# A change to a kernel

A Trainium2 kernel in raw Bass. Each change is traced through the code before it is run; then its result is given, and at the end why.

## The inputs

From the reference program:

~~~python
kernel_name = 'mk_decoder_preln_d1_seqx_r8_ef5d93'
~~~

The reference program's inputs, by name, type and shape:

~~~text
x: float32 [4, 512, 128]
ctx_1024: float32 [4, 77, 128]
L0_attn_Wq: float32 [128, 128]
L0_attn_bq: float32 [128]
L0_attn_Wk: float32 [128, 128]
L0_attn_bk: float32 [128]
L0_attn_Wv: float32 [128, 128]
L0_attn_bv: float32 [128]
L0_attn_Wo: float32 [128, 128]
L0_attn_bo: float32 [128]
L0_attn_rel_key: float32 [256, 8]
L0_xattn_Wq: float32 [128, 128]
L0_xattn_Wk: float32 [128, 128]
L0_xattn_Wv: float32 [128, 128]
L0_xattn_Wp: float32 [128, 128]
L0_xattn_bp: float32 [128]
L0_xattn_ln_g: float32 [8]
L0_xattn_ln_b: float32 [8]
L0_ffn_gate_w: float32 [8, 128]
L0_ffn_lb_bias: float32 [8]
L0_ffn_w1: float32 [8, 128, 128]
L0_ffn_w2: float32 [8, 128, 128]
L0_ffn_cfc: float32 [128, 128]
L0_ffn_cproj: float32 [128, 128]
~~~

## The kernel

This version passes the check below. Parts that the changes do not touch are left out, as marked.

~~~python
from contextlib import ExitStack
import numpy as np
import concourse.bass as bass
from concourse import mybir
F32 = mybir.dt.float32
ALU = mybir.AluOpType
ACT = mybir.ActivationFunctionType
AX_X = mybir.AxisListType.X
B, S, D = 4, 512, 128
H, HD = 16, 8
HQ = 4
M = 77
# ... lines 13 to 15 left out
TB = S // T
# ... lines 17 to 40 left out
def build(nc, x, ctx_in, pack_a, pack_b, rel_base, out):
# ... lines 42 to 45 left out
    with ExitStack() as stack:
        def sb(name, shape):
            return stack.enter_context(nc.sbuf_tensor(name, shape, F32))
        def sem(name):
            return stack.enter_context(nc.semaphore(name))
# ... lines 51 to 53 left out
        cb = {n: pb_sb[:, a:z] for n, (a, z) in cols_b.items()}
        ident = ca["ident"]
        X = sb("X", [128, B * TB, D])
        stage = sb("stage", [128, TB, D])
        xc = sb("xc", [128, TB, D])
        sq = sb("sq", [128, TB, D])
        xnT = sb("xnT", [128, S])
        stat = sb("stat", [128, 6, TB * H])
        qT = sb("qT", [128, B * S])
        k_v = sb("k_v", [128, 2, B * S])
        kT = k_v[:, 0, :]
        V = k_v[:, 1, :].rearrange("p (t h d) -> p t h d", h=H, d=HD)
        V_now = sb("V_now", [128, TB, H, HQ * HD])
# ... lines 67 to 71 left out
        prob = sb("prob", [128, 4, 2, S])
        pt_even = sb("pt_even", [128, 3, H, T])
        pt_odd = sb("pt_odd", [128, 1, H, T])
        pt_diag = sb("pt_diag", [128, 2, H, T])
        pt_full = [pt_even, pt_odd]
        ctx_k = sb("ctx_k", [M, B * D])
        ctx_v = sb("ctx_v", [M, B * D])
        khT = sb("khT", [128, 2, B * M])
        x_qT_early = sb("x_qT", [128, 2, 2, S])
        spaced = sb("spaced", [128, TB, 2, T])
        x_max = sb("x_max", [128, TB * T])
        x_key0 = sb("x_key0", [128, H * M])
        x_key1 = sb("x_key1", [128, H * M])
# ... lines 85 to 88 left out
        spread = spread2[:, 0, :]
        oT = sb("oT", [128, T])
        rec = sb("rec", [128, T])
        prob_flat = prob[:].rearrange("p a b c -> p (a b c)")
        diag_flat = pt_diag[:].rearrange("p a h i -> p (a h i)")
        stage_flat = stage[:].rearrange("p t d -> p (t d)")
        xn_first = [xnT[:], prob_flat[:, 0:S]]
        stat_first = [stat[:, :, b * TB:b * TB + TB] for b in range(B)]
        x_pT = [prob_flat[0:M, i * XG * S:(i + 1) * XG * S].rearrange("p (g i) -> p g i", g=XG) for i in range(2)]
        x_key = [a.rearrange("p (h j) -> p h j", h=H) for a in
                 (x_key0[:], x_key1[:],
                  q_blk.rearrange("p a b c -> p (a b c)")[:, 0:XW], q_rel.rearrange("p a b c -> p (a b c)")[:, 0:XW])]
        odd_flat = pt_odd[:].rearrange("p a h i -> p (a h i)").rearrange("p (f s i) -> p f s i", f=2, s=2)
        x_qT = [x_qT_early[:, 0], x_qT_early[:, 1], odd_flat[:, 0], odd_flat[:, 1]]
        x_o = [diag_flat[:, i * S:(i + 1) * S] for i in range(2)]
        x_oT, x_out = diag_flat[:, 2 * S:3 * S], diag_flat[:, 3 * S:4 * S].rearrange("p (t d) -> p t d", t=TB)
        x_rec = [diag_flat[:, 4 * S + 32 * i:4 * S + 32 * i + 32] for i in range(2)]
        scratch = pt_even[:].rearrange("p a b c -> p (a b c)")
        names, at = {}, 0
        for name, rows, width in (("ctx", M, 512),
                                  ("ctxT", 128, B * M)):
            names[name] = scratch[0:rows, at:at + width]
            at += width
        ctxT = names["ctxT"]
        ctx_sb = names["ctx"].rearrange("p (b d) -> p b d", b=B)
        xn_of = [qT[:, b * S:(b + 1) * S] for b in range(B)]
        RELU = 5
        relu = prob_flat[:, 0:RELU * S].rearrange("p (a b) -> p a b", a=RELU)
        hidden = prob_flat[:, RELU * S:(RELU + 3) * S].rearrange("p (a b) -> p a b", a=3)
        w_all = [a.rearrange("p (e i) -> p e i", e=E) for a in
                 (k_v[:].rearrange("p a b -> p (a b)"), q_both[:].rearrange("p a b c d -> p (a b c d)"))]
        wT = xnT[0:TB * E, 0:T]
# ... lines 121 to 125 left out
        psS = stack.enter_context(nc.psum_tensor("psS", [128, 4, 512], F32))
        psT = stack.enter_context(nc.psum_tensor("psT", [128, 2, 512], F32))
# ... lines 128 to 132 left out
        q_stored, out_stored = sem("q_stored"), sem("out_stored")
        q_rep_loaded = [sem("q_rep_loaded0"), sem("q_rep_loaded1")]
        ctx_loaded = sem("ctx_loaded")
# ... lines 136 to 142 stand in the diff
        bias_added = sem("bias_added")
        transposed = sem("transposed")
        psT_read = [sem("psT_read0"), sem("psT_read1")]
        psT_ready = [sem("psT_ready0"), sem("psT_ready1")]
        q_ready, k_ready = sem("q_ready"), sem("k_ready")
        qT_ready = sem("qT_ready")
        v_ready = sem("v_ready")
        q_blk_ready, q_rel_ready = sem("q_blk_ready"), sem("q_rel_ready")
        scores_ready, max_ready = sem("scores_ready"), sem("max_ready")
        scores_read = sem("scores_read")
        psO_ready, psO_read = sem("psO_ready"), sem("psO_read")
# ... lines 154 to 157 left out
        ctx_k_copied, ctx_v_copied = sem("ctx_k_copied"), sem("ctx_v_copied")
# ... lines 159 to 180 left out
        ONE = 1
# ... lines 182 to 232 left out
        def copies_of(g, u, i):
            blk = ORDER[g % TB]
            js = units(blk)[i]
            bank = psT[:, (first_unit[g, u] + i) % 2, :]
# ... lines 237 to 260 left out
            return KEY_PIECES + PIECES * f + i
        def pieces_of(g, u):
            b, n = divmod(g, TB)
# ... lines 264 to 271 stand in the diff
            def load_tokens(b):
                sp.dma_start(X[:, b * TB:(b + 1) * TB, :], x[b].rearrange("(t p) d -> p t d", p=T)).then_inc(x_loaded[b], 16)
            load_tokens(0)
# ... lines 275 to 287 left out
            def store_queries(b):
                sp.wait_ge(qT_ready, b + 1 + ONE)
                sp.dma_start(q_dram[bass.ds(b, 1), :, T:T + S].rearrange("o p i -> p (o i)"),
                             qT[:, bass.ds(b * S, S)]).then_inc(q_stored, 16)
# ... lines 292 to 338 left out
        def _(pool):
            nc.gpsimd.memset(q_rep[:], 1.0).then_inc(const_ready, 1)
            nc.gpsimd.memset(pt_diag[:], 0.0).then_inc(const_ready, 1)
            def add_bias(b):
                pool.wait_ge(ln_var, b + 1)
                xt = X[:, b * TB:(b + 1) * TB, :]
                nc.gpsimd.tensor_tensor(xt, xt, cb["bo"].unsqueeze(1).to_broadcast([128, TB, D]),
                                        ALU.add).then_inc(bias_added, 1)
# ... lines 347 to 355 left out
            def mask_keys(b):
                nc.gpsimd.tensor_tensor(x_key[b].rearrange("p (s h) j -> p s h j", s=2),
# ... lines 358 to 360 left out
                                        ALU.mult).then_inc(x_key_ready, 1)
            def prepare(f):
                pool.wait_ge(ln_var, B + f + 1)
                xt = X[:, f * TB:(f + 1) * TB, :]
                nc.gpsimd.tensor_tensor(xt, xt, cb["xbp"].unsqueeze(1).to_broadcast([128, TB, D]),
                                        ALU.add).then_inc(bias_added, 1)
            def build_queries(b, first):
                for n, blk in blocks():
# ... lines 369 to 371 left out
                    nc.gpsimd.tensor_tensor(
# ... lines 373 to 375 left out
                        ALU.mult).then_inc(q_blk_ready, 1)
                    pool.wait_ge(q_rep_loaded[slot], (b * 2 + n // 2 + 1) * 16 * 2 * QT)
                    nc.gpsimd.tensor_tensor(
                        q_rel[:, slot].rearrange("p (g i) h -> p g i h", i=QT),
                        q_rep[:, slot].rearrange("p h (g i) -> p g i h", i=QT),
                        ca["query_mask"].unsqueeze(1).unsqueeze(3).to_broadcast([128, T // QT, QT, HH]),
                        ALU.mult).then_inc(q_rel_ready, 1)
                    if first and n == 0:
                        pool.wait_ge(qT_ready, PRO)
                        pool.wait_ge(psO_read, PRO)
                    if first and n == 2:
                        pool.wait_ge(hn_var, 1)
                        root(stat[0:M], TB * H, M)
# ... lines 389 to 414 left out
            pool.wait_ge(const_ready, 2)
            pool.wait_ge(a_loaded, 16)
# ... lines 417 to 423 stand in the diff
            def copy_values(first, end):
                elements = bass.ds((first - 1) % B, end - first)
                nc.gpsimd.memset(V_now[0:M, first:end], 0.0).then_inc(x_v_ready, 1)
                pool.wait_ge(x_v_ready, 3 if first == 0 else 1)
                mine = V_now[0:M, first:end].rearrange("p t (q r) c -> p t q r c", r=2)
                for i in range(2):
                    nc.gpsimd.memset(mine[:, :, :, i, 2 * HD + i:2 * HD + i + 1], 1.0)
                    ins = nc.gpsimd.tensor_copy(
                        mine[:, :, :, i, i * HD:i * HD + HD],
                        ctx_v[:].rearrange("p (t q r d) -> p t q r d", t=B, r=2, d=HD)[:, elements, :, i, :])
                ins.then_inc(x_v_ready, 1)
            root_heads(B - 2)
            pool.wait_ge(ctx_v_copied, 1)
# ... lines 437 to 444 left out
            pool.wait_ge(ln_done, 2 * B)
# ... lines 446 to 450 left out
        def _(act):
            for started in (*psT_read, scores_read):
                act.sem_inc(started, ONE)
            def squares(b):
                st = stat_first[b]
                act.wait_ge(ln_sums, b + 1)
                nc.scalar.activation(st[:, 4, :], st[:, 0, :], ACT.Copy, scale=-1.0 / D).then_inc(ln_means, 1)
                act.wait_ge(ln_means, b + 1)
                for t in range(TB):
                    ins = nc.scalar.activation(sq[:, t, :], X[:, b * TB + t, :], ACT.Square, bias=st[:, 4, t:t + 1],
                                               accum_out=st[:, 1, t:t + 1])
                ins.then_inc(ln_squares, 1)
            def copy_first(b):
                for half in range(2):
                    act.wait_ge(psT_ready[half], b + 1 + ONE)
                    if half == 0 and b > 1:
                        act.wait_ge(psO_ready, b - 1 + ONE)
                    nc.scalar.activation(xn_first[b % 2][:, half * 256:half * 256 + 256], psT[:, half, 0:256],
                                         ACT.Copy).then_inc(psT_read[half], 1)
            def project_k(b):
                act.wait_ge(k_ready, b + 1)
                nc.scalar.activation(kT[:, b * S:(b + 1) * S], psS[:, 1, :], ACT.Identity,
                                     bias=ca["bk"]).then_inc(scores_read, 1)
# ... lines 474 to 478 left out
            project_k(0)
            copy_first(1)
            project_k(1)
            copy_first(2)
            act.wait_ge(c_tr, 1)
# ... lines 484 to 493 stand in the diff
            def copy_units(s):
                g, u = divmod(s, BS)
                blk = ORDER[g % TB]
                for i in range(len(units(blk))):
# ... lines 498 to 503 left out
                    for dst, src in copies_of(g, u, i):
                        ins = nc.scalar.activation(dst, src, ACT.Copy)
                    ins.then_inc(psT_read[k % 2], 1)
            def copy_keys(b):
                act.wait_ge(piece_ready, b + 1)
                nc.scalar.activation(khT[:, :, b * M:b * M + M], psM[:, 256:256 + 2 * M].rearrange("p (s j) -> p s j", s=2),
                                     ACT.Identity, scale=cb["ln_g"], bias=cb["k_b"]).then_inc(piece_read, 1)
            def copy_tokens_half(f, half):
                act.wait_ge(piece_ready, piece_at(f, half) + 1)
                nc.scalar.activation(xnT[:, half * 256:half * 256 + 256], psM[:, 256:512], ACT.Copy).then_inc(piece_read, 1)
            def copy_queries_half(f, half):
                act.wait_ge(piece_ready, piece_at(f, 2 + half) + 1)
                nc.scalar.activation(stage_flat[:, half * 256:half * 256 + 256], psM[:, 256:512],
                                     ACT.Copy).then_inc(piece_read, 1)
            def copy_heads_tile(f, t):
                act.wait_ge(piece_ready, piece_at(f, 4 + t) + 1)
                nc.scalar.activation(x_qT[f][:, :, t * T:t * T + T], psM[:, 256:512].rearrange("p (s i) -> p s i", s=2),
                                     ACT.Identity, scale=cb["ln_g"], bias=cb["q_b"]).then_inc(piece_read, 1)
            def exponentials(s):
# ... lines 523 to 529 left out
                for half in range(2):
                    ins = nc.scalar.activation(prob[:, s % 4, half, 0:wide], psS[:, bank + half, at:at + wide],
# ... lines 532 to 553 left out
            def copy_front(b, bank):
                act.wait_ge(transposed, b + 1)
                nc.scalar.activation(xn_of[b], bank, ACT.Copy).then_inc(xn_copied, 1)
# ... lines 557 to 561 left out
            def copy_weights(b, bank):
# ... lines 563 to 565 left out
                nc.scalar.activation(wT, bank, ACT.Copy).then_inc(wT_copied, 1)
            def copy_heads(f):
                act.wait_ge(x_heads_ready, f - 1)
                nc.scalar.activation(x_qT[f], psT[:], ACT.Identity, scale=cb["ln_g"],
                                     bias=cb["q_b"]).then_inc(x_heads_read, 1)
            def x_exp(n):
# ... lines 572 to 574 left out
                nc.scalar.activation(x_pT[n % 2], psS[0:M], ACT.Exp).then_inc(xs_exp, 1)
            def copy_out(b, i):
# ... lines 577 to 579 left out
                nc.scalar.activation(x_o[i], (psO, psM)[i], ACT.Copy).then_inc(x_o_copied[i], 1)
            def copy_back(b):
# ... lines 582 to 584 left out
                nc.scalar.activation(x_oT, psM[:], ACT.Copy).then_inc(x_back_read, 1)
# ... lines 586 to 592 left out
            for b in range(1, B):
                x_exp(b * HQ)
                copy_out(b - 1, 1)
                if b == 1:
                    act.wait_ge(x_queries_ready, 1)
                    nc.scalar.activation(stage_flat, psO, ACT.Copy).then_inc(x_queries_read, 1)
# ... lines 599 to 615 left out
            def rectify(k):
# ... lines 617 to 620 left out
                nc.scalar.activation(relu[:, k % RELU], psS[:, k % 4, :], ACT.Relu).then_inc(h_relu, 1)
# ... lines 622 to 651 left out
        def _(dve):
            class Chain:
# ... lines 654 to 659 left out
                def link(self, ins):
                    self.n += 1
                    ins.then_inc(vec_step, 1)
                    dve.wait_ge(vec_step, self.base + self.n)
# ... lines 664 to 666 left out
            def refine(st, groups, i):
                dve.wait_ge(seeded, i + 1)
                newton(st, groups, 5, 3)
            def newton(st, groups, old, new):
                var, guess, t = st[:, 2, 0:groups], st[:, old, 0:groups], st[:, 1, 0:groups]
                c.link(v.scalar_tensor_tensor(out=t, in0=var, scalar=-0.5, in1=guess, op0=ALU.mult, op1=ALU.mult))
                c.link(v.tensor_tensor(t, t, guess, ALU.mult))
                c.link(v.scalar_tensor_tensor(out=st[:, new, 0:groups], in0=t, scalar=1.5, in1=guess,
                                              op0=ALU.add, op1=ALU.mult))
            def seed_by_bits(st, groups):
                bits = st[:, 2, 0:groups].bitcast(mybir.dt.int32)
# ... lines 678 to 693 stand in the diff
            def ln_variance():
                ln_square()
                ln_sum()
            def ln_sum():
                c.link(v.reduce_sum(stat[:, 1, 0:TB], sq[:], AX_X))
                v.tensor_scalar(stat[:, 2, 0:TB], stat[:, 1, 0:TB], 1.0 / D, EPS,
                                ALU.mult, ALU.add).then_inc(ln_var, 1)
            def ln_scale(seeds, stage_used=None):
                refine(stat, TB, seeds)
# ... lines 703 to 705 left out
            def ln_multiply():
                v.tensor_tensor(stage[:], xc[:], stat[:, 3, 0:TB].unsqueeze(2).to_broadcast([128, TB, D]),
                                ALU.mult).then_inc(ln_done, 1)
            def layer_norm(b, seeds, stage_used=None):
                ln_centre(b)
# ... lines 711 to 730 stand in the diff
                refine(st, groups, seeds)
                head_multiply(xc_, st, parts)
            def head_multiply(xc_, st, parts):
                dst = spaced[0:parts].rearrange("p t s (g c) -> p (t s g) c", c=32)[:, :, 0:2 * HD]
                v.tensor_tensor(dst.rearrange("p q (r d) -> p q r d", d=HD),
                                xc_.rearrange("p (q r d) -> p q r d", r=2, d=HD),
                                st[:, 3, 0:TB * H].rearrange("p (q r) -> p q r", r=2).unsqueeze(3)
                                .to_broadcast([parts, TB * HH, 2, HD]), ALU.mult).then_inc(hn_done, 1)
            def heads(ap):
                return ap.rearrange("p (g d) -> p g d", d=HD)
            for started in (qT_ready, psO_read, y_added):
                dve.sem_inc(started, ONE)
            def project_q(b):
                dve.wait_ge(q_ready, b + 1)
                v.tensor_scalar(qT[:, b * S:(b + 1) * S], psS[:, 0, :], ca["bq"], SCALE,
                                ALU.add, ALU.mult).then_inc(qT_ready, 1)
            def project_v(b):
                dve.wait_ge(psO_ready, b + 1 + ONE)
                v.tensor_tensor(V[:, b * TB:(b + 1) * TB, :, :].rearrange("p t h d -> p t (h d)"),
                                psO.rearrange("p (t f) -> p t f", t=TB),
                                ca["bv"].unsqueeze(1).to_broadcast([128, TB, D]), ALU.add).then_inc(psO_read, 1)
            xc_flat, sq_flat = (a[:].rearrange("p t d -> p (t d)") for a in (xc, sq))
            def first_sum(b):
                dve.wait_ge(x_loaded[b], 16)
                v.reduce_sum(stat_first[b][:, 0, :], X[:, b * TB:(b + 1) * TB, :], AX_X).then_inc(ln_sums, 1)
            def first_variance(b):
                dve.wait_ge(ln_squares, b + 1)
                v.tensor_scalar(stat_first[b][:, 2, :], stat_first[b][:, 1, :], 1.0 / D, EPS,
                                ALU.mult, ALU.add).then_inc(ln_var, 1)
# ... lines 760 to 765 stand in the diff
                for t in range(TB):
                    ins = v.tensor_scalar(stage[:, t, :], X[:, b * TB + t, :], stat_first[b][:, 4, t:t + 1],
                                          stat_first[b][:, 3, t:t + 1], ALU.add, ALU.mult)
                ins.then_inc(ln_done, 1)
# ... lines 770 to 779 left out
            v.tensor_scalar(rel0[:], ca["rel"][0:HD, :], ca["rel"][0:HD, 0:1], None,
                            ALU.subtract).then_inc(rel0_ready, 1)
# ... lines 782 to 784 left out
            project_v(0)
            project_q(1)
            first_variance(3)
            first_scale(3)
            project_v(1)
# ... lines 790 to 796 stand in the diff
                dve.wait_ge(psO_ready, PRO + k + 1)
                v.tensor_tensor(oT[:], psO[:, 0:T], rec[:], ALU.mult).then_inc(psO_read, 1)
            def add_y(k, tile):
                dve.wait_ge(y_ready, k + 1)
                xt = X[:, bass.ds(tile, 1), :].rearrange("p o d -> p (o d)")
                v.tensor_tensor(xt, psM[:, T:2 * T], xt, ALU.add).then_inc(y_added, 1)
            dve.wait_ge(const_ready, 2)
            c.loop(0, FIRST_LN * B, 0)
            def copy_units(s):
                g, u = divmod(s, BS)
                blk = ORDER[g % TB]
                for i in range(len(units(blk))):
# ... lines 809 to 814 left out
                    for dst, src in copies_of(g, u, i):
                        ins = v.tensor_copy(dst, src)
                    ins.then_inc(psT_read[k % 2], 1)
            def spread_sums(g):
                dve.wait_ge(scores_read, PRO + (g + 1) * BS)
                c.link(v.reciprocal(row_inv[:], row_sum[:, g % 2, :]))
                v.tensor_tensor(spread2[:].rearrange("p r (u i) -> p r u i", i=QG),
                                row_inv[:].rearrange("p (u r) -> p r u", r=2).unsqueeze(3)
                                .to_broadcast([128, 2, BS, QG]),
                                ca["row_query"].unsqueeze(1).unsqueeze(1).to_broadcast([128, 2, BS, QG]),
                                ALU.mult).then_inc(spread_ready, 1)
            def x_max_half(f, j, banks=psT):
# ... lines 827 to 830 left out
                v.tensor_reduce(x_max[:, t * T:t * T + T].rearrange("p (g c) -> p g c", c=XG * HD)
                                [:, 2 * pair:2 * pair + 2, 2 * HD:2 * HD + XG],
                                banks[:, :, 0:XG * M].rearrange("p g (h j) -> p g h j", h=XG),
                                AX_X, ALU.max, negate=True).then_inc(x_probe_read, 1)
            def x_shift(f, bank=psT[:, 1, :]):
                dve.wait_ge(x_shift_ready, f + 1)
                dve.wait_ge(x_probe_ready, probes(f + 1))
                v.tensor_tensor(x_qT[f], bank.unsqueeze(1).to_broadcast([128, 2, S]), x_qT[f],
                                ALU.add).then_inc(x_shift_read, 1)
            def maxima(s):
                bank, at = bank_at(s)
                dve.wait_ge(scores_ready, s + 1)
                v.tensor_reduce(neg_max[:, s % 4], psS[:, bank:bank + 2, 0:read_width(*divmod(s, BS))],
                                AX_X, ALU.max, negate=True).then_inc(max_ready, 1)
            def maxima_of_pair(s):
                bank, at = bank_at(s)
                dve.wait_ge(scores_ready, s + 2)
                v.tensor_reduce(neg_max[:, s % 4:s % 4 + 2, :].rearrange("p s b -> p b s"),
                                psS[:, bank:bank + 2, :].rearrange("p b (s j) -> p b s j", s=2)
                                [:, :, :, 0:read_width(*divmod(s, BS))],
                                AX_X, ALU.max, negate=True).then_inc(max_ready, 1)
            for s in range(ALL_STEPS):
# ... lines 853 to 857 left out
                if g == 2 and u == 0:
                    dve.wait_ge(bias_added, B)
                if g > 1 and u == 0:
# ... lines 861 to 866 stand in the diff
                    maxima_of_pair(s)
                    copy_units(s - 2)
                    copy_units(s - 1)
                if s == KEYS_AT:
                    dve.wait_ge(ctx_k_copied, 1)
                    head_centre(ctx_k[:], xc_flat[0:M], sq_flat[0:M], stat[0:M], M, TB * H)
                if s == KEYS_SCALED:
                    dve.wait_ge(x_max_cleared, 2)
                    head_scale(xc_flat[0:M], stat[0:M], M, TB * H, B)
                b, n = divmod(g, TB)
# ... lines 877 to 883 stand in the diff
                    ln_square()
                if f >= 0 and n == 1 and u == 3:
                    ln_sum()
                if f >= 0 and n == 1 and u == 5:
                    refine(stat, TB, B + 1 + 2 * f)
# ... lines 889 to 901 stand in the diff
                    dve.wait_ge(piece_ready, piece_at(f - 1, 0))
                    head_multiply(xc_flat, stat, 128)
# ... lines 904 to 907 left out
            def front_scale(b):
                refine(stat, TB, 3 * B + b)
# ... lines 910 to 920 left out
            def pairs_of_experts():
                mine = r_z.unsqueeze(2).to_broadcast([128, TB * E, E])
                other = r_z.rearrange("p (t e) -> p t e", t=TB).unsqueeze(2).to_broadcast([128, TB, E, E])
                return mine.rearrange("p (t e) f -> p t e f", t=TB), other
            def route_compare(b, logits):
                dve.wait_ge(g_exp, b + 1)
                v.tensor_tensor(r_z.rearrange("p (t e) -> p t e", t=TB),
                                logits.rearrange("p (t e) -> p t e", t=TB),
                                cb["lb"].unsqueeze(1).to_broadcast([128, TB, E]), ALU.add).then_inc(g_read, 1)
                dve.wait_ge(g_read, b + 1)
                mine4, other = pairs_of_experts()
                c.link(v.tensor_tensor(r_gt.rearrange("p (t e f) -> p t e f", t=TB, e=E), mine4, other, ALU.is_lt))
            def route_ties(b):
                mine4, other = pairs_of_experts()
                c.link(v.tensor_tensor(r_eq.rearrange("p (t e f) -> p t e f", t=TB, e=E), mine4, other, ALU.is_equal))
                before = cb["before"].unsqueeze(1).to_broadcast([128, TB, E * E])
                eq = r_eq.rearrange("p (t f) -> p t f", t=TB)
                c.link(v.tensor_tensor(eq, eq, before, ALU.mult))
# ... lines 939 to 946 left out
            def route_weights(b):
                w3 = r_w.rearrange("p (t e) -> p t e", t=TB)
                c.link(v.reduce_sum(r_sum, w3, AX_X))
                c.link(v.tensor_scalar(r_sum, r_sum, 1e-6, None, ALU.add))
# ... lines 951 to 954 left out
                v.tensor_tensor(r_we.rearrange("p (e t) -> p t e", t=TB), w3,
                                r_inv.unsqueeze(2).to_broadcast([128, TB, E]), ALU.mult).then_inc(we_ready, 1)
            def x_norm(b, i):
# ... lines 958 to 965 left out
                for r in range(2):
                    ins = v.tensor_tensor(
                        x_out[:, :, 64 * i:64 * i + 64].rearrange("p t (g r d) -> p t g r d", r=2, d=HD)[:, :, :, r, :],
                        bank[:, :, r * HD:r * HD + HD].rearrange("p (t g) d -> p t g d", t=TB),
                        rec[:, :, :, r].unsqueeze(3).to_broadcast([128, TB, XG, HD]), ALU.mult)
                ins.then_inc(x_normed[i], 1)
            def x_add(b, y):
                dve.wait_ge(x_y_ready, b + 1)
                dve.wait_ge(bias_added, B + b + 1)
                xt = X[:, b * TB:(b + 1) * TB, :]
                v.tensor_tensor(xt, y.rearrange("p (t d) -> p t d", t=TB), xt, ALU.add).then_inc(x_added, 1)
# ... lines 977 to 980 left out
            refine(stat, TB * H, B + 2 * (B - 1))
            dve.wait_ge(piece_ready, piece_at(2, 0))
            head_multiply(xc_flat, stat, 128)
            finish(BLOCKS - 1)
# ... lines 985 to 991 stand in the diff
            x_max_half(1, 7)
            x_shift(1)
            refine(stat, TB, B - 1 + 2 * B)
            ln_multiply()
            dve.wait_ge(x_tokens_ready, 1)
            v.tensor_copy(xnT[:], psM).then_inc(x_tokens_read, 1)
# ... lines 998 to 1000 left out
            for b in range(1, B):
# ... lines 1002 to 1006 left out
                if b == 3:
                    route(0, psT[:, 0, 0:TB * E])
                    front_scale(1)
                if more:
                    x_max_half(b + 1, 3)
# ... lines 1012 to 1018 stand in the diff
                    head_subtract(stage_flat, xc_flat, stat, 128, TB * H)
                    head_square(xc_flat, sq_flat)
                    head_sum(sq_flat, stat, TB * H)
# ... lines 1022 to 1025 left out
                if b == 1:
                    seed_by_bits(stat, TB * H)
                    newton(stat, TB * H, 5, 3)
                    newton(stat, TB * H, 3, 5)
                if more:
                    x_max_half(b + 1, 6)
                if b == 1:
                    newton(stat, TB * H, 5, 3)
                    dve.wait_ge(x_heads_ready, 1)
                    head_multiply(xc_flat, stat, 128)
# ... lines 1036 to 1047 left out
            route(1, psT[:, 1, 0:TB * E])
            def weigh(k):
# ... lines 1050 to 1055 left out
                v.tensor_tensor(hidden[:, k % 3], relu[:, k % RELU], w_all[b % 2][:, e, :], ALU.mult).then_inc(h_weighed, 1)
            for b in range(B):
# ... lines 1058 to 1060 left out
                for i in range(1, TURNS):
# ... lines 1062 to 1070 left out
                    if b == 0 and i == 8:
                        route_ties(2)
                    if b == 1 and i == 1:
# ... lines 1074 to 1080 stand in the diff
                        ln_square()
                    if b == 1 and i == 5:
                        ln_sum()
# ... lines 1084 to 1095 left out
                xt = X[:, b * TB:(b + 1) * TB, :]
                v.tensor_tensor(xt, psT[:, b % 2, :].rearrange("p (t d) -> p t d", t=TB), xt, ALU.add).then_inc(e_added, 1)
        @block.tensor
        def _(pe):
            mm = nc.tensor.matmul
            for started in (*psT_ready, psO_ready):
                pe.sem_inc(started, ONE)
            def turn_first(b):
                pe.wait_ge(ln_done, b + 1)
                for half in range(2):
                    pe.wait_ge(psT_read[half], b + ONE)
                    for i in range(2):
                        ins = nc.tensor.transpose(psT[:, half, i * T:i * T + T], stage[:, 2 * half + i, :], ident)
                    ins.then_inc(psT_ready[half], 1)
            def project_qk(b):
                for half in range(2):
                    pe.wait_ge(psT_read[half], b + 1 + ONE)
                pe.wait_ge(qT_ready, b + ONE)
                mm(psS[:, 0, :], ca["wq"], xn_first[b % 2], start=True, stop=True).then_inc(q_ready, 1)
                pe.wait_ge(scores_read, b + ONE)
                mm(psS[:, 1, :], ca["wk"], xn_first[b % 2], start=True, stop=True).then_inc(k_ready, 1)
            def project_v(b):
                pe.wait_ge(psO_read, b + ONE)
                for t in range(TB):
                    ins = mm(psO[:, t * D:t * D + D], xn_first[b % 2][:, t * T:t * T + T], ca["wv"], start=True, stop=True)
                ins.then_inc(psO_ready, 1)
            pe.wait_ge(a_loaded, 16)
            turn_first(0)
            project_qk(0)
            turn_first(1)
            project_v(0)
            project_qk(1)
            turn_first(2)
            project_v(1)
            pe.wait_ge(ctx_loaded, 16)
            for b in range(B):
                ins = nc.tensor.transpose(psM[:, b * M:b * M + M], ctx_sb[:, b, :], ident[0:M, 0:M])
            ins.then_inc(c_tr, 1)
# ... lines 1134 to 1148 stand in the diff
                    for quadrant in range(4):
                        val, w = mine[quadrant][n]
                        ins = mm(psO[quadrant * 32:quadrant * 32 + 32, 0:T], val, w,
                                 start=(i == 0 and n == 0), stop=(i == HQ - 1 and n == len(mine[0]) - 1))
                if i == HQ - 1:
                    ins.then_inc(psO_ready, 1)
            def project_o(k, w):
# ... lines 1156 to 1163 stand in the diff
                g, u = divmod(s, BS)
                b, n = divmod(g, TB)
                blk = ORDER[n]
# ... lines 1167 to 1173 left out
                for c in range(QG // QT):
                    q0 = QG * u + QT * c
                    for half in range(2):
                        rows = slice(HALF_ROWS * half, HALF_ROWS * (half + 1))
                        mm(psS[32 * c:32 * c + 32, bank + half, at:at + wide],
                           q_blk[rows, g % 2, q0:q0 + QT, :].rearrange("p i h -> p (i h)"),
                           kT[rows, b * S:b * S + wide], start=True, stop=False)
                for c in range(QG // QT):
# ... lines 1182 to 1184 left out
                    for half in range(2):
                        rows = slice(HALF_ROWS * half, HALF_ROWS * half + QT * HD + QT)
                        ins = mm(psS[32 * c:32 * c + 32, bank + half, at + lo:at + wide],
# ... lines 1188 to 1205 left out
            def attend_block(g, i):
# ... lines 1207 to 1217 left out
                def parts(h):
# ... lines 1219 to 1221 left out
            def sum_rows(k):
                pe.wait_ge(spread_ready, k + 1)
                pe.wait_ge(y_added, k + ONE)
# ... lines 1225 to 1231 left out
            def key_piece(b, g):
                if b == 0:
                    pe.wait_ge(hn_done, 1)
                    pe.wait_ge(y_added, g - 1 + ONE)
# ... lines 1236 to 1241 left out
            def tokens_piece(f, half):
                pe.wait_ge(ln_done, B + f + 1)
# ... lines 1244 to 1247 left out
            def queries_piece(f, half):
                pe.wait_ge(piece_read, piece_at(f, 2 + half))
                for i in range(2):
                    at = (2 * half + i) * T
                    ins = mm(psM[:, 256 + i * D:256 + i * D + D], xnT[:, at:at + T], cb["xwq"], start=True, stop=True)
# ... lines 1253 to 1259 left out
            def probe(to, f, g, t):
                rows = slice(g * XG * HD, (g + 1) * XG * HD)
                for i in range(2):
                    h = HH * i + 2 * g
                    ins = mm(to[:, i * 2 * M:(i + 1) * 2 * M], x_qT[f][rows, i, t * T:t * T + T],
                             x_key[f][rows, h:h + 2, :].rearrange("p h j -> p (h j)"), start=True, stop=True)
                return ins
            def x_probe_half(f, j, banks=psT):
# ... lines 1268 to 1274 left out
            def x_shift_of(f, bank=psT[:, 1, :]):
# ... lines 1276 to 1279 left out
            def early_probe(g, u):
                if u < 2:
                    pe.wait_ge(psO_read, PRO + g - 1)
                    pe.wait_ge(y_added, g - 1 + ONE)
# ... lines 1284 to 1286 left out
                pe.wait_ge(piece_read, pieces_until(g, u + 1))
                x_probe_half(*divmod(EARLY_PROBES.index((g, u)), 2 * TB), psOM)
            for s in range(ALL_STEPS):
# ... lines 1290 to 1295 stand in the diff
                        attend_block(g - 1, u - 2)
                elif u % 2 == 0:
                    scores(s)
# ... lines 1299 to 1313 left out
                for f, i in pieces_of(g, u):
                    if u > 4:
                        pe.wait_ge(rec_copied, g)
                    else:
                        pe.wait_ge(y_added, g - 1 + ONE)
# ... lines 1319 to 1335 left out
            def front_experts(b, to):
                pe.wait_ge(ln_done, 2 * B + b + 1)
# ... lines 1338 to 1417 left out
            pe.wait_ge(ln_done, 2 * B)
            pe.wait_ge(y_added, BLOCKS + ONE)
# ... lines 1420 to 1486 left out
            def up(k):
# ... lines 1488 to 1493 left out
                mm(psS[:, k % 4, :], cb["w1"][:, e * D:e * D + D], xn_of[b], start=True, stop=True).then_inc(h_ready, 1)
# ... lines 1495 to 1572 left out
    before = np.broadcast_to((np.arange(E)[None, :] < np.arange(E)[:, None]).astype(np.float32).reshape(1, -1),
                             (128, E * E))
# ... lines 1575 to 1604 left out
~~~

## The check

Each version is built for the chip and then run in the instruction-level simulator with its race detector on. The run must end, and the outputs must be finite and agree with the reference within bounds. A version can fail by a data race, a semaphore race, a deadlock, NaN or inf, wrong values, a read of memory that it has not written, or a refusal by the build. The simulator fills memory that was never written with NaN and refuses most reads of bytes that still belong to an earlier tile.

## Change 1, to the kernel above

~~~diff
--- before.py
+++ after.py
@@ -136,7 +136,7 @@
         const_ready = sem("const_ready")
         rel0_ready = sem("rel0_ready")
         vec_step = sem("vec_step")
-        ln_sums, ln_means, ln_squares = sem("ln_sums"), sem("ln_means"), sem("ln_squares")
+        ln_sums, ln_means, ln_squares, ln_roots = sem("ln_sums"), sem("ln_means"), sem("ln_squares"), sem("ln_roots")
         ln_var = sem("ln_var")
         seeded = sem("seeded")
         ln_done = sem("ln_done")
@@ -264,8 +264,8 @@
             if b == 0:
                 return []
             return {(1, 6): [(b - 1, 0)], (2, 1): [(b - 1, 1)], (2, 2): [(b - 1, 2)], (2, 3): [(b - 1, 3)],
-                    **({(0, 6): [(b - 2, 4)], (1, 1): [(b - 2, 5)], (1, 2): [(b - 2, 6)], (1, 3): [(b - 2, 7)]}
-                       if b > 1 else {})}.get((n, u), [])
+                    **({(0, 6): [(b - 2, 4)], (1, 0 if b == 2 else 1): [(b - 2, 5)], (1, 1 if b == 2 else 2): [(b - 2, 6)],
+                        (1, 3): [(b - 2, 7)]} if b > 1 else {})}.get((n, u), [])
         block = stack.enter_context(nc.Block())
         @block.sync
         def _(sp):
@@ -417,7 +417,8 @@
             for b in range(B):
                 pool.wait_ge(ln_var, b + 1)
                 root(stat_first[b], TB)
-            pool.wait_ge(ln_done, B)
+            pool.wait_ge(ln_roots, B)
+            pool.wait_ge(qT_ready, 1 + ONE)
             build_queries(0, True)
             for b in range(1, B):
                 build_queries(b, False)
@@ -484,10 +485,10 @@
             nc.scalar.activation(ctxT, psM[:, 0:B * M], ACT.Copy).then_inc(c_copied, 1)
             project_k(2)
             copy_first(3)
+            project_k(3)
             act.wait_ge(c_kv, 1)
-            nc.scalar.activation(ctx_k[:], psS[0:M, 2, :], ACT.Copy).then_inc(ctx_k_copied, 1)
-            nc.scalar.activation(ctx_v[:], psS[0:M, 3, :], ACT.Copy).then_inc(ctx_v_copied, 1)
-            project_k(3)
+            nc.scalar.activation(ctx_k[:], psT[0:M, 0, :], ACT.Copy).then_inc(ctx_k_copied, 1)
+            nc.scalar.activation(ctx_v[:], psT[0:M, 1, :], ACT.Copy).then_inc(ctx_v_copied, 1)
             def copy_inverses(g):
                 act.wait_ge(sums_ready, g + 1)
                 nc.scalar.activation(rec[:], psM[:, 0:T], ACT.Copy).then_inc(rec_copied, 1)
@@ -678,16 +679,15 @@
                 guess = st[:, 5, 0:groups].bitcast(mybir.dt.int32)
                 c.link(v.tensor_scalar(guess, bits, 1, None, ALU.logical_shift_right))
                 c.link(v.tensor_scalar(guess, guess, -1, ROOT_BITS, ALU.mult, ALU.add))
-            def ln_mean(b):
+            def ln_total(b):
                 xt = X[:, bass.ds(b * TB, TB), :]
                 c.link(v.reduce_sum(stat[:, 0, 0:TB], xt, AX_X))
-                c.link(v.tensor_scalar(stat[:, 4, 0:TB], stat[:, 0, 0:TB], 1.0 / D, None, ALU.mult))
             def ln_subtract(b):
                 xt = X[:, bass.ds(b * TB, TB), :]
-                c.link(v.tensor_tensor(xc[:], xt, stat[:, 4, 0:TB].unsqueeze(2).to_broadcast([128, TB, D]),
-                                       ALU.subtract))
+                c.link(v.scalar_tensor_tensor(out=xc[:], in0=stat[:, 0, 0:TB].unsqueeze(2).to_broadcast([128, TB, D]),
+                                              scalar=-1.0 / D, in1=xt, op0=ALU.mult, op1=ALU.add))
             def ln_centre(b):
-                ln_mean(b)
+                ln_total(b)
                 ln_subtract(b)
             def ln_square():
                 c.link(v.tensor_tensor(sq[:], xc[:], xc[:], ALU.mult))
@@ -711,20 +711,22 @@
                 ln_variance()
                 ln_scale(seeds, stage_used)
             def head_centre(src, xc_, sq_, st, parts, groups):
-                head_mean(src, st, groups)
+                head_total(src, st, groups)
                 head_subtract(src, xc_, st, parts, groups)
                 head_square(xc_, sq_)
                 head_sum(sq_, st, groups)
-            def head_mean(src, st, groups):
+            def head_total(src, st, groups):
                 c.link(v.reduce_sum(st[:, 0, 0:groups], heads(src), AX_X))
-                c.link(v.tensor_scalar(st[:, 4, 0:groups], st[:, 0, 0:groups], 1.0 / HD, None, ALU.mult))
             def head_subtract(src, xc_, st, parts, groups):
-                mean = st[:, 4, 0:groups].unsqueeze(2).to_broadcast([parts, groups, HD])
-                c.link(v.tensor_tensor(heads(xc_), heads(src), mean, ALU.subtract))
+                total = st[:, 0, 0:groups].unsqueeze(2).to_broadcast([parts, groups, HD])
+                c.link(v.scalar_tensor_tensor(out=heads(xc_), in0=total, scalar=-1.0 / HD, in1=heads(src),
+                                              op0=ALU.mult, op1=ALU.add))
             def head_square(xc_, sq_):
                 c.link(v.tensor_tensor(sq_, xc_, xc_, ALU.mult))
             def head_sum(sq_, st, groups):
                 c.link(v.reduce_sum(st[:, 1, 0:groups], heads(sq_), AX_X))
+                head_variance(st, groups)
+            def head_variance(st, groups):
                 c.link(v.tensor_scalar(st[:, 2, 0:groups], st[:, 1, 0:groups], 1.0 / HD, EPS, ALU.mult, ALU.add))
                 dve.sem_inc(hn_var, 1)
             def head_scale(xc_, st, parts, groups, seeds):
@@ -760,6 +762,7 @@
             def first_scale(b):
                 dve.wait_ge(ln_var, b + 1)
                 refine(stat_first[b], TB, b)
+                dve.sem_inc(ln_roots, 1)
                 dve.wait_ge(ln_means, b + 1)
                 if b:
                     dve.wait_ge(psT_ready[1], b + ONE)
@@ -790,7 +793,6 @@
             project_q(2)
             project_v(2)
             project_q(3)
-            project_v(3)
             c.done()
             def finish(k):
                 dve.wait_ge(rec_copied, k + 1)
@@ -861,6 +863,8 @@
                     add_y(g - 2, tile_of(g - 2))
                 if not in_pair(g, u):
                     maxima(s)
+                    if s == 1:
+                        project_v(B - 1)
                     if s >= 2:
                         copy_units(s - 2)
                 elif u % 2 == 0:
@@ -877,7 +881,7 @@
                 f = b - 1
                 if f >= 0 and n == 1 and u == 0:
                     dve.wait_ge(y_added, (f + 1) * TB + ONE)
-                    ln_mean(f)
+                    ln_total(f)
                 if f >= 0 and n == 1 and u == 1:
                     ln_subtract(f)
                 if f >= 0 and n == 1 and u == 2:
@@ -889,13 +893,15 @@
                     ln_multiply()
                 if f >= 0 and n == 2 and u == 4:
                     dve.wait_ge(piece_read, piece_at(f, 3) + 1)
-                    head_mean(stage_flat, stat, TB * H)
+                    head_total(stage_flat, stat, TB * H)
                 if f >= 0 and n == 2 and u == 5:
                     head_subtract(stage_flat, xc_flat, stat, 128, TB * H)
                 if f >= 0 and n == 2 and u == 6:
                     head_square(xc_flat, sq_flat)
                 if f >= 0 and n == 2 and u == 7:
-                    head_sum(sq_flat, stat, TB * H)
+                    c.link(v.reduce_sum(stat[:, 1, 0:TB * H], heads(sq_flat), AX_X))
+                if f >= 0 and n == 3 and u == 1:
+                    head_variance(stat, TB * H)
                 if f >= 1 and n == 0 and u == 4:
                     refine(stat, TB * H, B + 2 * f)
                 if f >= 1 and n == 0 and u == 5:
@@ -985,7 +991,7 @@
             add_y(BLOCKS - 1, tile_of(BLOCKS - 1))
             dve.wait_ge(y_added, BLOCKS + ONE)
             x_max_half(1, 5)
-            ln_mean(B - 1)
+            ln_total(B - 1)
             ln_subtract(B - 1)
             x_max_half(1, 6)
             ln_variance()
@@ -1012,7 +1018,7 @@
                 x_norm(b - 1, 1)
                 if b == 1:
                     dve.wait_ge(x_queries_read, 1)
-                    head_mean(stage_flat, stat, TB * H)
+                    head_total(stage_flat, stat, TB * H)
                 if more:
                     x_max_half(b + 1, 4)
                 if b == 1:
@@ -1074,7 +1080,7 @@
                         route_weights(2)
                     if b == 1 and i == 2:
                         dve.wait_ge(x_added, B)
-                        ln_mean(3)
+                        ln_total(3)
                     if b == 1 and i == 3:
                         ln_subtract(3)
                     if b == 1 and i == 4:
@@ -1134,15 +1140,14 @@
             project_qk(2)
             turn_first(3)
             project_v(2)
+            project_qk(3)
             pe.wait_ge(c_copied, 1)
             pe.wait_ge(b_loaded, 16)
             for b in range(B):
-                mm(psS[0:M, 2, b * D:b * D + D], ctxT[:, b * M:b * M + M], cb["xwk"], start=True, stop=True)
+                mm(psT[0:M, 0, b * D:b * D + D], ctxT[:, b * M:b * M + M], cb["xwk"], start=True, stop=True)
             for b in range(B):
-                ins = mm(psS[0:M, 3, b * D:b * D + D], ctxT[:, b * M:b * M + M], cb["xwv"], start=True, stop=True)
+                ins = mm(psT[0:M, 1, b * D:b * D + D], ctxT[:, b * M:b * M + M], cb["xwv"], start=True, stop=True)
             ins.then_inc(c_kv, 1)
-            project_qk(3)
-            project_v(3)
             def attend(i, parts):
                 mine = [parts(quadrant * HQ + i) for quadrant in range(4)]
                 for n in range(len(mine[0])):
@@ -1156,8 +1161,6 @@
                 pe.wait_ge(psO_read, PRO + k + 1)
                 mm(psM[:, T:2 * T], oT[:], w, start=True, stop=True).then_inc(y_ready, 1)
             pe.wait_ge(rel_loaded, 16 * 2 * QT)
-            pe.wait_ge(ctx_k_copied, 1)
-            pe.wait_ge(ctx_v_copied, 1)
             pe.wait_ge(qT_ready, PRO)
             pe.wait_ge(scores_read, PRO)
             def scores(s):
@@ -1290,6 +1293,11 @@
                 g, u = divmod(s, BS)
                 if not in_pair(g, u):
                     scores(s)
+                    if s == 1:
+                        project_v(B - 1)
+                    if s == 2:
+                        pe.wait_ge(ctx_k_copied, 1)
+                        pe.wait_ge(ctx_v_copied, 1)
                     if s >= 2:
                         transpose_weights(s - 2)
                     if g and 2 <= u <= 5:
~~~

### Trace

1. The diff, hunk by hunk.
 - A semaphore `ln_roots` is added.
 - `pieces_of`: for b == 2, pieces 5 and 6 move to (1,0) and (1,1).
 - Pool waits on `ln_roots` B and `qT_ready` 1+ONE instead of `ln_done` B.
 - ACT: `project_k(3)` goes ahead of the context copies, which now read psT banks 0 and 1.
 - DVE: `ln_mean` becomes `ln_total`, and the subtract becomes a `scalar_tensor_tensor`. The head forms change alike. `head_variance` is split off, at n 3, u 1.
 - `first_scale` increments `ln_roots`.
 - DVE `project_v(3)` moves to s == 1.
 - PE: `project_qk(3)` goes first, the context products go to psT, `project_v(B - 1)` runs after scores(1), and the two ctx waits move to s == 2.

2. Semaphore `ln_roots`. `refine` ends in `newton`, whose three instructions are all `c.link`, each waited on. `dve.sem_inc(ln_roots, 1)` follows completed writes. Four calls give 4, which meets `pool.wait_ge(ln_roots, B)`. Each `first_scale` first waits `ln_var` b+1 and `seeded`, and Pool's `root` calls precede its `ln_roots` wait. There is no cycle.

3. Does Pool's `build_queries(0, True)` read qT too early? `project_q(0)` raises `qT_ready` from ONE to ONE+1 = 2, exactly the new wait. Block (0, n=0) reads batch 0's columns, which are complete. Before n=1 it still waits on `qT_ready` PRO and `psO_read` PRO.

4. Do those waits deadlock now that DVE's `project_v(3)` sits in the loop? DVE reaches it after maxima(0) and maxima(1), which need scores(0) and scores(1). Those are g=0 scores and need the q_blk and q_rel of n=0, which Pool issues before its PRO waits. PE then issues `project_v(3)`, which waits `psO_read` 3+ONE = 4, given by DVE's `project_v(2)`. DVE waits `psO_ready` 3+1+ONE = 5, given by PE. The chain completes, provided `in_pair(0,1)` is false. That definition is left out.

5. Context products in psT. PE's `project_qk(3)` waits `psT_read[half]` >= 5 on both banks, after `copy_first(3)`. The products into psT follow it on the same queue, so both banks are free. `c_kv` rises on the last product, and the Trainium skill's TensorE page has matmuls complete in program order. ACT then reads `psT[0:M, 0, :]` and `psT[0:M, 1, :]`. Four products of 128 columns fill all 512 columns. Each `start=True` clears bits but not data, so the disjoint columns survive.

6. The next psT write is `transpose_weights(0)` at s == 2, directly after the new waits on `ctx_k_copied` and `ctx_v_copied`. The early probes write psOM, not psT. This closes if s == 2 is unpaired.

7. Does the prologue cycle with the new ACT order? PE's `project_qk(3)` waits `scores_read` 4, given by ACT `project_k(2)`, and `qT_ready` 4, given by DVE `project_q(2)`. `copy_first(3)` waits `psO_ready` 3, from V(0) and V(1). ctxT is copied before `project_k(2)`. It finishes.

8. The new subtract gives in0 * (-1/D) + in1, with in0 the total broadcast over [128, 4, 128] and in1 = X, which is X minus the mean. The head form uses [parts, 64, 8] with -1/HD and is equivalent. Row 0 is written by the linked reduce before it. All operands are SBUF starting at partition 0. Link counts run through `self.n`, and each first refine still makes three links.

9. Split `head_variance`: row 1 is reduced at (2,7), and row 2 is written at (3,1). DVE's LN work on stat in the loop is at n 1. The refine that uses the seed is at the next batch's n 0, u 4, or after the loop for the last. The order holds in the printed lines.

10. Pieces for b == 2: 4 at (0,6), 5 at (1,0), 6 at (1,1), 7 at (1,3) are still ascending. `head_multiply` at n 0, u 5 precedes piece 4. At (1,0) g = 9, and PE waits `y_added` 8+ONE. DVE adds y of block 7 at the start of g = 9, u 0. PE's `project_o(7)` call is in left-out lines, so its place before the piece loop cannot be confirmed. `early_probe` makes the same wait for u < 2.

11. What does the delayed PE `project_v(3)` read? `mm(psO[...], xn_first[b % 2][...], ca["wv"])` with b = 3 selects `xn_first[1]` = `prob_flat[:, 0:S]`. With prob shaped [128, 4, 2, S] that is exactly `prob[:, 0, 0, :]`, bytes 0 to 2047 of prob on each partition.

12. Who writes those bytes next? ACT's `exponentials(0)` writes `prob[:, s % 4, half, 0:wide]`, so for s = 0, half = 0 it is `prob[:, 0, 0, 0:wide]`. Formerly `project_v(3)` preceded scores(0) on PE, so the scores(0) → maxima(0) → exponentials(0) chain implied that V's operand had been read.

13. Now PE runs scores(0), scores(1), project_v(3). maxima(0) needs only `scores_ready` 1 and gives `max_ready` 1. ACT's earlier waits are `k_ready` 4 and `c_kv` 1, both raised before `project_v(3)` on PE. DVE's V add comes after maxima(1), hence after the increment that releases exponentials(0). Nothing printed orders PE's read before ACT's write.

14. Could the left-out head of `exponentials` close it? Lines 523 to 529 are unchanged and might wait on `psO_ready`, but the earlier order needed no such wait. A wait on `max_ready` or on weights of s-4 would not cover s = 0.

15. Do other readers of moved data matter? V reaches Pool behind `psO_read` PRO, and psO is unused by attend before g = 1. xnT, the other first buffer, is not read by V(3).

16. Forecast. Riskiest is PE's read of `prob[:, 0, 0, :]` in the delayed `project_v(3)` against ACT's first exponential. It is unordered on the printed lines, and the race detector should meet it in the first steps. The unseen piece and pair schedules are lesser doubts. A data race is expected.

Verdict before the run: it fails with a data race (chance of passing: 25 in 100).

### Result

The version failed with a data race.

~~~text
RaceCondition: Single-core race (core 0)
WRITE(prob) without proper synchronization with prior op READ(prob) which is PE instruction #81, but this WRITE is only synchronized with PE instructions through #64.
Prior Instruction I-3111 :  PE Matmult wait:S[psO_read]>=4 out=[dt.float32@psOM_set:[[1024, 128], [1, 128]]] in=[dt.float32@pack_a_sb_set+384:[[1070, 128], [1, 128]], dt.float32@prob_set:[[4096, 128], [1, 128]]] start_tensor_calc=True stop_tensor_calc=True tile_size=(128, 128) tile_position=(0, 0) 
Current Instruction I-492 : ACT Activation wait:S[max_ready]>=1 out=[dt.float32@prob_set:[[4096, 128], [1, 272]], dt.float32@row_sum_set:[[32, 128], [1, 1]]] in=[dt.float32@psS_set:[[2048, 128], [1, 272]], dt.float32@neg_max_set:[[8, 128], [1, 1]], 1, 0] func=ActivationFunctionType.Exp 
Prior Instruction Traceback:
  File 
~~~

## Trying a fix

Steps 11 to 13 found this fault: PE #81 is `project_v(3)`'s first matmul reading `prob`; the ACT write, released by `max_ready` 1, knows PE only through #64. Moving the operand to slot 3 supplies order through `scores(3)` while keeping V delayed and the first exponential unheld.

~~~diff
--- before.py
+++ after.py
@@ -93,5 +93,5 @@
         diag_flat = pt_diag[:].rearrange("p a h i -> p (a h i)")
         stage_flat = stage[:].rearrange("p t d -> p (t d)")
-        xn_first = [xnT[:], prob_flat[:, 0:S]]
+        xn_first = [xnT[:], prob_flat[:, 6 * S:7 * S]]
         stat_first = [stat[:, :, b * TB:b * TB + TB] for b in range(B)]
         x_pT = [prob_flat[0:M, i * XG * S:(i + 1) * XG * S].rearrange("p (g i) -> p g i", g=XG) for i in range(2)]
~~~

Columns 3072 to 3583 lie within the 4096 of `prob_flat`. `exponentials(3)` should follow `max_ready` from scores issued after `project_v(3)`, so the read is ordered before that write. No semaphore count or space total changes. The risks are a left-out early use of slot 3 and a second fault in the moved pieces or the context products in psT. A pass is likely. Chance of passing: 80 in 100.

The patched version passed the check.

The pass confirms that slot 3 removes the reported race and that no second fault shows in the simulator; the patched version was not run on a chip. It cures the fault, adding no wait and giving up no part of the change. That `exponentials(3)` waits for step 3's maximum is a guess at left-out lines. An ACT wait for `psO_ready` `B + ONE` before the first exponential should also serve, but would hold it until V(3); it was not run.

## Why change 1 failed

A buffer that one engine reads may be overwritten by another only once a semaphore chain that starts at its last read, or at a later instruction of the reading engine that completes after that read, reaches the writer; the rule follows from the engines' separate instruction streams. Before the change, V(3) stood ahead of `scores(0)` on PE, so the scores' increment also covered the read.

The Trainium skill's architecture overview calls unsynchronized concurrent access to the same memory a real hazard. On a chip, a late PE read would take exponentials into V of batch 3. How often that happens was not run.

The trace in hindsight. The forecast was right, and steps 11 to 13 decided it; they hold.

The message settles step 14's doubt: the unprinted head of `exponentials` supplies no covering wait for the first step. The pass of the patched version settles, for the simulator, the doubts of steps 4, 6 and 10 about pairing and the piece schedule. Step 2's four calls rest partly on left-out lines, since only `first_scale(3)` is printed. Step 15's remark that V reaches Pool rests on left-out lines too.

To carry over. When an engine's read is moved later on its queue, find which buffer the read aliases and check that, where the first later writer runs elsewhere, its semaphore chain passes through an increment made at or after that read's completion.
